# A change to a kernel

A Trainium2 kernel in raw Bass. Each change is traced through the code before it is run; then its result is given, and at the end why.

## The inputs

From the reference program:

~~~python
kernel_name = 'mk_adaln_ffn_d1_seqx_r2_156cc9'
~~~

The reference program's inputs, by name, type and shape:

~~~text
x: float32 [8, 512, 1024]
cond_1: float32 [8, 1]
L0_cond_Wq: float32 [1024, 1024]
L0_cond_Wk: float32 [1024, 1024]
L0_cond_Wv: float32 [1024, 1024]
L0_cond_Wo: float32 [1024, 1024]
L0_ffn_weight: float32 [1024, 1024]
L0_ffn_bias: float32 [1024]
~~~

## The kernel

This version passes the check below. Parts that the changes do not touch are left out, as marked.

~~~python
import concourse.bass as bass
from concourse import mybir
from contextlib import ExitStack
F32 = mybir.dt.float32
F32R = mybir.dt.float32r
BF16 = mybir.dt.bfloat16
ALU = mybir.AluOpType
ACT = mybir.ActivationFunctionType
AX = mybir.AxisListType
P = 128
B, S, D = 8, 512, 1024
DH = 64
KT = D // P
HG = 4
NG = D // DH // HG
EG = HG * DH
# ... lines 17 to 22 left out
MAGIC = 12582912.0
TILES = B * S // P
def due(value):
    return not isinstance(value, int) or value > 0
def apart(eng, passed):
    eng.sem_inc(passed, 1)
def adaln_ffn_kernel(nc, x, xT, cond, wq, wk, wv, wo, wf, bias, out):
# ... lines 30 to 32 left out
    with ExitStack() as ctx:
        def sb(name, shape, dt, scope=ctx):
            return scope.enter_context(nc.sbuf_tensor(name, shape, dt))
        def sem(name):
            return ctx.enter_context(nc.semaphore(name))
# ... lines 38 to 42 left out
        alpha = sb("alpha", [P, 3], F32)
# ... lines 44 to 50 left out
        HALF = D // 2
        CH = KT // 2
# ... lines 53 to 56 left out
        v_tmp = sb("v_tmp", [P, 4, HALF], F32, v_ctx)
        wv_last = sb("wv_last", [P, 3, 2, CH * HALF], F32R, v_ctx)
        xv = sb("xv", [P, 7, 2, CH * P], F32R, v_ctx)
        v_out = sb("v_out", [P, 2, D // DH // 2, 2, DH], F32R, v_ctx)
        v_ctx.close()
        WP = KT * EG
# ... lines 63 to 67 left out
        w_raw_all = sb("w_raw", [P, 2 * WP], F32)
        w_raw = [w_raw_all[:, i * WP:(i + 1) * WP].rearrange("p (k e) -> p k e", e=EG) for i in range(2)]
# ... lines 70 to 98 left out
        proj_ps = [ctx.enter_context(nc.psum_tensor(f"proj_ps{i}", [P, S], F32)) for i in range(2)]
        s_ps = [ctx.enter_context(nc.psum_tensor(f"s_ps{i}", [P, S], F32)) for i in range(2)]
        wf_totals = s_ps[0][:, S - KT:S]
        t_ps = [ctx.enter_context(nc.psum_tensor(f"t_ps{i}", [P, S], F32)) for i in range(2)]
        o_ps = [ctx.enter_context(nc.psum_tensor(f"o_ps{i}", [P, S], F32)) for i in range(2)]
# ... lines 104 to 110 stand in the diff
        x_in = [sem(f"x_in{i}") for i in range(4)]
        x_hi_done = sem("x_hi_done")
        x_lo_done = [sem(f"x_lo_done{i}") for i in range(2)]
# ... lines 114 to 116 left out
        proj_lo_done = sem("proj_lo_done")
# ... lines 118 to 125 left out
        pt_hi_done = sem("pt_hi_done")
        pt_lo_done = sem("pt_lo_done")
        pv_done = sem("pv_done")
# ... lines 129 to 142 stand in the diff
                pe.wait_ge(wqk_lo_done, g * 4 + gi + 1)
            if gi == 0:
                pe.wait_ge(x_lo_done[k % 2], it * (KT // 2) + k // 2 + 1)
            col = slice(n * P, (n + 1) * P)
# ... lines 147 to 149 left out
            for i, (l, r) in enumerate(passes):
                mm = pe.matmul(out, l, r, start=(k == 0 and i == 0), stop=(k == KT - 1 and i == 2))
            if gi == NPROJ - 1:
                mm.then_inc(x_free, 1)
            elif k == KT - 1:
                mm.then_inc(proj_done, 1)
        def proj_ready(eng, it, gi):
            if gi == NPROJ - 1:
                eng.wait_ge(x_free, it * KT + KT)
            else:
                if due(count := it * (NPROJ - 1) + gi + 1):
                    eng.wait_ge(proj_done, count)
        def halves(gi):
            _, blk = groups[gi]
            return [(2 * blk, slice(0, DH), slice(DH, P)), (2 * blk + 1, slice(DH, P), slice(0, DH))]
        def evac_hi(act, it, gi):
            kind, n = groups[gi]
            bank = proj_ps[gi % 2]
            proj_ready(act, it, gi)
            if due(count := (it - 1) * UNITS + (n + 1) * 2 * QT):
                act.wait_ge(s_done, count)
            if kind == "q":
                act.wait_ge(scale_ready, it + 1)
            for head, src, _ in halves(gi):
                if kind == "q":
                    act.activation(q_st[src, head, :], bank[src, :], ACT.Copy,
                                   scale=q_scale[src, 0:1]).then_inc(proj_hi_done, 1)
                else:
                    if head % 2 == 0:
                        if due(count := it * 32):
                            act.wait_ge(k_swapped[n], count)
                    act.activation(k_st[src, head, :], bank[src, :], ACT.Copy).then_inc(proj_hi_done, 1)
        def evac_lo(dve, it, gi):
            kind, n = groups[gi]
            bank = proj_ps[gi % 2]
            for i, (head, src, dst) in enumerate(halves(gi)):
                if due(count := it * NEV + EVAC[gi] - 1 + i):
                    dve.wait_ge(proj_hi_done, count)
                if kind == "q":
                    dve.scalar_tensor_tensor(out=q_st[dst, head, :], in0=bank[src, :], scalar=q_scale[src, 0:1],
                                             in1=q_st[src, head, :].bitcast(F32), op0=ALU.mult,
                                             op1=ALU.subtract).then_inc(proj_lo_done, 1)
                else:
# ... lines 193 to 199 stand in the diff
        def scores(pe, it, u):
            h, qt = divmod(u, QT)
# ... lines 202 to 207 stand in the diff
            q = q_st[:, h, qt * P:(qt + 1) * P]
            pe.matmul(s_ps[u % 2][:, 0:w], q, k_sw[:, h, 0:w], start=True, stop=False)
            pe.matmul(s_ps[u % 2][:, 0:w], q, k_st[:, h, 0:w], start=False, stop=True).then_inc(s_done, 1)
        def mask_max(dve, it, u):
# ... lines 212 to 215 left out
            if due(count := n - 3):
                dve.wait_ge(t_done, count)
            apart(dve, max_may_start)
            dve.tensor_tensor_reduce(prob[:, u % 4, 0:w], s_ps[u % 2][:, 0:w], mask[:, S - w:S], 1.0,
                                     -MASKED, ALU.add, ALU.min, row_min[:, u % 4:u % 4 + 1]).then_inc(max_done, 1)
# ... lines 221 to 230 left out
        def normalise(pool, it, u):
# ... lines 232 to 234 left out
            pool.tensor_tensor(prob[:, u % 4, 0:w], prob[:, u % 4, 0:w],
                               row_inv[:, u % 4:u % 4 + 1].broadcast_to([P, w]), ALU.mult).then_inc(norm_done, 1)
        def transpose(pe, it, u):
# ... lines 238 to 242 left out
            for kb in range(qt + 1):
                mm = pe.transpose(t_ps[u % 2][:, kb * P:(kb + 1) * P], prob[:, u % 4, kb * P:(kb + 1) * P],
                                  ident[:, :])
            mm.then_inc(t_done, 1)
        def pt_view(buf, qt):
            return buf[:, 0:qt + 1, qt * P:(qt + 1) * P]
        def pt_high(act, it, u):
# ... lines 250 to 255 left out
            act.activation(pt_view(pt_hi[h % 2], qt), t_ps[u % 2][:, 0:(qt + 1) * P]
                           .rearrange("p (k q) -> p k q", q=P), ACT.Copy).then_inc(pt_hi_done, 1)
        def pt_low(dve, it, u):
# ... lines 259 to 261 left out
            dve.tensor_tensor(pt_view(pt_lo[h % 2], qt), t_ps[u % 2][:, 0:(qt + 1) * P]
                              .rearrange("p (k q) -> p k q", q=P), pt_view(pt_hi[h % 2], qt).bitcast(F32),
                              ALU.subtract).then_inc(pt_lo_done, 1)
        def times_v(pe, it, h):
# ... lines 266 to 268 left out
            for kb in range(QT):
                q0 = kb * P
                v = v_st[:, kb, h, :]
                for part in (pt_lo, pt_hi):
                    mm = pe.matmul(o_ps[h % 2][:, q0:S], v, part[h % 2][:, kb, q0:S],
                                   start=(kb == 0 and part is pt_lo), stop=(kb == QT - 1 and part is pt_hi))
            mm.then_inc(pv_done, 1)
        def o_lower(act, it, h):
# ... lines 277 to 280 left out
            act.activation(o_low[dst, :], o_ps[h % 2][DH:P, :], ACT.Copy).then_inc(o_low_done, 1)
        def o_add(dve, it, h):
# ... lines 283 to 287 left out
            dve.tensor_tensor(o_sum[h // 2][dst, :], o_ps[h % 2][0:DH, :], o_low[dst, :],
                              ALU.add).then_inc(o_sum_done[h % 2], 1)
        def store_o(sp, it, g, b, blk):
            for parity in range(2):
                sp.wait_ge(o_sum_done[parity], it * NBLK + blk + 2)
            row = g * NBLK + blk
            sp.dma_start(oT[bass.ds(row, 1), :, bass.ds(b, 1), :].rearrange("a p b s -> p (a b s)"), o_sum[blk][:, :]).then_inc(o_out[blk], 16)
        def load_x(sp, it, b):
            for half in x_lo_done:
                if due(count := it * (KT // 2)):
                    sp.wait_ge(half, count)
            for n, arrived in enumerate(x_in):
                ks = slice(n * KT // 4, (n + 1) * KT // 4)
                sp.dma_start(x_raw[:, ks, :], xT[bass.ds(b, 1), :, ks, :].rearrange("a p k s -> p (a k) s"))\
                  .then_inc(arrived, 16)
        def x_high(act, it, k):
            if k % 2 == 0:
                act.wait_ge(x_in[k // 2], (it + 1) * 16)
            if isinstance(it, int) and it == 0:
                act.wait_ge(v_product_done, V_LAST + 3)
            if due(count := (it - 1) * KT + k + 1):
                act.wait_ge(x_free, count)
            act.activation(x_hi[:, k, :], x_raw[:, k, :], ACT.Copy).then_inc(x_hi_done, 1)
        def x_low(eng, it, k):
            if isinstance(it, int) and it == 0:
                eng.wait_ge(v_product_done, V_LAST + 4)
            eng.wait_ge(x_hi_done, it * KT + k + 1)
            eng.tensor_tensor(x_lo[:, k, :], x_raw[:, k, :], x_hi[:, k, :].bitcast(F32),
                              ALU.subtract).then_inc(x_lo_done[k % 2], 1)
        def batch_scale(dve, it, b):
# ... lines 318 to 324 stand in the diff
        def load_v(sp, it, g, b, h):
            if due(count := it * HG - HG + h + 1):
                sp.wait_ge(pv_done, count)
            sp.dma_start(v_st[:, :, h, :].bitcast(F32), v_scr[bass.ds(b, 1), :, :, g, h, :].rearrange("a t p d -> p (a t) d"))\
              .then_inc(v_in[h], 16)
        def load_w(sp, g):
# ... lines 331 to 341 stand in the diff
                eng.tensor_tensor(w_lo[w][:, :, cols], w_raw[w][:, :, cols], w_hi[w][:, :, cols].bitcast(F32),
                                  ALU.subtract).then_inc(wqk_lo_done, 1)
# ... lines 344 to 350 stand in the diff
                    eng.wait_ge(proj_done, it * (NPROJ - 1) + gi + 1)
                eng.activation(w_hi[w][:, :, cols], w_raw[w][:, :, cols], ACT.Copy).then_inc(wqk_hi_done, 1)
        y_ps = [proj_ps, s_ps]
# ... lines 354 to 358 left out
        wf_in = [sem(f"wf_in{i}") for i in range(2)]
        wf_abs_done = sem("wf_abs_done")
        wf_q_done = sem("wf_q_done")
        wf_total = sem("wf_total")
        wf_stored = [sem(f"wf_stored{i}") for i in range(2)]
        wf_q_in = sem("wf_q_in")
        wf_chain = sem("wf_chain")
# ... lines 366 to 388 left out
        def wo_high(act, k):
# ... lines 390 to 394 left out
            act.activation(wo_hi[k], wo_raw[k % 2], ACT.Copy).then_inc(wo_hi_done, 1)
# ... lines 396 to 399 left out
        def load_o(sp, t, p):
# ... lines 401 to 406 left out
            sp.dma_start(o_raw[p].rearrange("p (k s) -> p k s", s=P),
                         oT.rearrange("k p b s -> p k (b s)")[:, :, bass.ds(t * P, P)]).then_inc(o_in[p], 16)
        def o_high(eng, t, p):
            if due(count := (t - p) * 8 + 16):
                eng.wait_ge(o_in[p], count)
            if isinstance(t, int) and t < 2:
                eng.wait_ge(x_free, STEPS * KT)
                eng.activation(o_hi[p], o_raw[p], ACT.Copy).then_inc(o_hi_done, 1)
# ... lines 415 to 419 left out
        def o_low_part(eng, t, p):
            eng.wait_ge(o_hi_done, t + 1)
            eng.tensor_tensor(o_lo[p], o_raw[p], o_hi[p].bitcast(F32), ALU.subtract).then_inc(o_lo_done, 1)
# ... lines 423 to 425 left out
        def attention_out(pe, t, p, half, k):
            first = isinstance(t, int) and t < 2
            if half == 0 and k == 0:
# ... lines 429 to 432 left out
                elif t == 0:
                    pe.wait_ge(proj_lo_done, STEPS * NEV)
# ... lines 435 to 440 left out
            for i, (a, b) in enumerate(((o_lo, wo_hi), (o_hi, wo_lo), (o_hi, wo_hi))):
                mm = pe.matmul(y_ps[p][half][:, :], a[p][:, o], b[k][:, w],
                               start=(k == 0 and i == 0), stop=(k == KT - 1 and i == 2))
            if k == KT - 1:
                mm.then_inc(y_done, 1)
# ... lines 446 to 448 left out
        def quantise(dve, t, p):
# ... lines 450 to 475 left out
            dve.tensor_scalar(y_q[p], y_int[:, :], MAGIC, None, ALU.subtract).then_inc(yq_done, 1)
            dve.tensor_scalar(stats[:, sc:sc + 1], stats[:, sc:sc + 1], alpha[:, 0:1], None, ALU.mult)\
               .then_inc(q_chain, 1)
        def transpose_y(pe, t, p):
# ... lines 480 to 485 left out
            for k in range(KT):
                mm = pe.transpose(yt_ps[:, k * P:(k + 1) * P], y_q[p][:, k * P:(k + 1) * P], identb[:, :])
            mm.then_inc(yt_done, 1)
# ... lines 489 to 494 left out
        def ternary(pe, t, p):
# ... lines 496 to 503 left out
            for half in range(2):
                w = slice(half * HALF, (half + 1) * HALF)
                for k in range(KT):
                    mm = pe.matmul(f_ps[half][:, :], yt_q[:, p, k, :], wf_q[:, k, w],
                                   start=(k == 0), stop=(k == KT - 1))
            mm.then_inc(f_done, 1)
        def load_tile(sp, t, p):
            if isinstance(t, int) and t < 2:
                sp.wait_ge(pv_done, STEPS * HG)
            else:
                if due(count := t - 1):
                    sp.wait_ge(x_bias_done, count)
            sp.dma_start(x_tile[:, p, :], x[bass.ds(t * P, P), :]).then_inc(x_tile_in[p], 16)
        def add_bias(pool, t, p):
            if isinstance(t, int) and t == 0:
                pool.wait_ge(bias_in, 16)
            if due(count := (t - p) * 8 + 16):
                pool.wait_ge(x_tile_in[p], count)
            if due(count := t - 1):
                pool.wait_ge(res_done, count)
            pool.tensor_tensor(x_bias[:, p, :], x_tile[:, p, :], bias_bc[:, :], ALU.add).then_inc(x_bias_done, 1)
        def finish(dve, t, p):
# ... lines 526 to 528 left out
            if due(count := (t - p) * 8 + 1):
                dve.wait_ge(out_done[p], count)
            for half in range(2):
                w = slice(half * HALF, (half + 1) * HALF)
                r = dve.scalar_tensor_tensor(out=res[:, p, w], in0=f_ps[half][:, :],
                                             scalar=stats[:, 3 * p + 2:3 * p + 3], in1=x_bias[:, p, w],
                                             op0=ALU.mult, op1=ALU.add)
            r.then_inc(res_done, 1)
        def store(sp, t, p):
            sp.wait_ge(res_done, t + 1)
            sp.dma_start(out[bass.ds(t * P, P), :], res[:, p, :]).then_inc(out_done[p], 16)
        def pairs(eng, body, end=TILES // 2):
            with eng.Fori(1, end) as i:
# ... lines 542 to 552 stand in the diff
        wv_in = [sem(f"wv_in{i}") for i in range(len(V_PIECES))]
        wv_hi_done = sem("wv_hi_done")
        wv_lo_done = sem("wv_lo_done")
        wv_sum_done = sem("wv_sum_done")
        ws_hi_done = sem("ws_hi_done")
        ws_lo_done = {c: sem(f"ws{c}_lo_done") for c in (S4, S2, S1, S3)}
# ... lines 559 to 564 stand in the diff
        v_ur_done = sem("v_ur_done")
        v_sum_done = sem("v_sum_done")
        v_hi_done = sem("v_hi_done")
        v_lo_done = sem("v_lo_done")
        v_stored = [sem(f"v_stored{i}") for i in range(2)]
        def wv_view(c, part):
            return (wv_first if c < 4 else wv_last)[:, c % 4, part, :].rearrange("p (k e) -> p k e", e=HALF)
        def wv_quad(i, j):
            return wv_raw[:, j * CH:(j + 1) * CH, i * HALF:(i + 1) * HALF]
        def xv_quad(n, i, j):
            return xv_raw[:, n % 2, j, i * CH * P:(i + 1) * CH * P]
        V_TMP_A, V_TMP_U, V_TMP_R, V_TMP_P = range(4)
# ... lines 577 to 589 stand in the diff
                  .then_inc(xv_in[n % 2], 16)
        def load_xv_first(sp, i):
            for j in range(2):
                sp.dma_start(xv_quad(0, i, j).rearrange("p (k s) -> p k s", s=P),
                             xT[0, :, i * CH:(i + 1) * CH, 2 * j * P:(2 * j + 1) * P]).then_inc(xv_first_in[i], 16)
        def load_wv(sp, i):
            for k in range(*V_PIECES[i]):
# ... lines 597 to 603 stand in the diff
        def wv_split(eng, k, low):
            for i, c in enumerate((A11, A21_PLAIN) if k < CH else (A12, A22)):
                raw = wv_raw[:, k, i * HALF:(i + 1) * HALF]
                if low:
                    eng.wait_ge(wv_hi_done, 2 * k + i + 1)
                    eng.tensor_tensor(wv_view(c, 1)[:, k % CH, :], raw, wv_view(c, 0)[:, k % CH, :].bitcast(F32),
                                      ALU.subtract).then_inc(wv_lo_done, 1)
                else:
                    eng.activation(wv_view(c, 0)[:, k % CH, :], raw, ACT.Copy).then_inc(wv_hi_done, 1)
        WV_SUM_PLACE = {S1: (1, 1), S3: (1, 0), S2: (0, 0), S4: (0, 1)}
        WV_SUM_COUNT = {S1: 1, S3: 2, S2: 3, S4: 4}
        WS_HI_COUNT = {S4: 1, S2: 2, S1: 3, S3: 4}
        def wv_sums(dve):
            a11, a12, a21, a22 = wv_quad(0, 0), wv_quad(0, 1), wv_quad(1, 0), wv_quad(1, 1)
            dve.wait_ge(wv_lo_done, 2 * KT)
            dve.tensor_tensor(a22, a21, a22, ALU.add).then_inc(wv_sum_done, 1)
            dve.tensor_tensor(a21, a11, a21, ALU.subtract).then_inc(wv_sum_done, 1)
            dve.wait_ge(wv_sum_done, 2)
            dve.tensor_tensor(a11, a22, a11, ALU.subtract).then_inc(wv_sum_done, 1)
            dve.wait_ge(wv_sum_done, 3)
            dve.tensor_tensor(a12, a12, a11, ALU.subtract).then_inc(wv_sum_done, 1)
# ... lines 625 to 651 stand in the diff
                                  ALU.subtract).then_inc(xv_lo_done, 1)
# ... lines 653 to 670 stand in the diff
            pool.wait_ge(xv_lo_done, base + B22 + 1)
            pool.wait_ge(xv_sum_done, done + 2)
            pool.tensor_tensor(b22, b22, b11, ALU.subtract).then_inc(xv_sum_done, 1)
# ... lines 674 to 709 stand in the diff
                pe.wait_ge(v_copy_done, done + 1)
            elif c == S1:
                bank = bank_z
                pe.wait_ge(v_sum_done, done + 1)
            elif c == S3:
                bank = bank_x[n % 2]
                pe.wait_ge(v_copy_done, done + 2)
            else:
                bank = bank_z
                pe.wait_ge(v_copy_done, done + 3)
            for k in range(CH):
                ks = slice(k * P, (k + 1) * P)
                for m, (xp, wp) in enumerate(((1, 0), (0, 1), (0, 0))):
                    mm = pe.matmul(bank[:, :], xv[:, c, xp, ks], wv_view(c, wp)[:, k, :],
                                   start=(k == 0 and m == 0 and c not in (S2, S3)), stop=(k == CH - 1 and m == 2),
                                   skip_group_check=(c in (S2, S3)))
# ... lines 726 to 764 stand in the diff
        def v_low(dve, n, q):
            dve.wait_ge(v_hi_done, 4 * n + q + 1)
            dve.tensor_tensor(v_out[:, q % 2, :, 1, :], v_source(n, q), v_out[:, q % 2, :, 0, :].bitcast(F32),
# ... lines 768 to 774 stand in the diff
            sp.dma_start(wf_tmp[n % 2], wf[:, n % KT, :]).then_inc(wf_in[n % 2], 16)
        def wf_abs(act, k):
            act.wait_ge(wf_in[k % 2], (k // 2 + 1) * 16)
            act.activation(wf_tmp[k % 2], wf_tmp[k % 2], ACT.Abs, accum_out=wf_sums[:, k:k + 1])\
               .then_inc(wf_abs_done, 1)
        def wf_add_partitions(pe):
            pe.wait_ge(wf_abs_done, KT)
            pe.wait_ge(v_lo_done, 4)
            pe.matmul(wf_totals, ones[:, :], wf_sums[:, :], start=True, stop=True).then_inc(wf_total, 1)
        def wf_scale(dve):
            dve.wait_ge(wf_total, 1)
            dve.tensor_reduce(alpha[:, 2:3], wf_totals, AX.X, ALU.add).then_inc(wf_chain, 1)
            dve.wait_ge(wf_chain, 1)
            dve.tensor_scalar(alpha[:, 0:1], alpha[:, 2:3], 1.0 / (D * D), EPS, ALU.mult, ALU.max)\
               .then_inc(wf_chain, 1)
# ... lines 790 to 805 stand in the diff
        def load_wf_q(sp):
            sp.wait_ge(wqk_lo_done, 4 * NG)
            sp.dma_start(wf_q, wf_scr).then_inc(wf_q_in, 16)
        def v_sp(sp):
# ... lines 810 to 813 left out
                load_wv(sp, i)
            load_xv(sp, 1)
            sp.dma_start(cond_bc[:, :], cond.rearrange("b a -> a b").broadcast_to([P, B])).then_inc(cond_in, 16)
# ... lines 817 to 828 stand in the diff
                    load_wf(sp, 1)
                    load_w(sp, 0)
                if WF_ABS_FROM <= n < WF_ABS_FROM + KT // 2:
                    for k in range(2):
                        load_wf(sp, 2 * (n - WF_ABS_FROM) + 2 + k)
                if WF_FROM <= n < WF_FROM + KT:
                    k = n - WF_FROM
# ... lines 836 to 848 stand in the diff
                v_product(pe, n, S4)
                v_product(pe, n, A12)
                v_product(pe, n, S2)
                v_product(pe, n, S1)
                v_product(pe, n, S3)
                v_product(pe, n, A22)
        def v_act(act):
# ... lines 856 to 883 stand in the diff
                    for gi in range(4):
                        split_w_qk(act, -1, 0, gi, False)
                xv_split(act, n + 1, B22, False)
                xv_split(act, n + 1, B21, False)
                v_high(act, n, 0)
                v_copy(act, n, V_TMP_U)
                if n == PAIRS - 1:
                    for k in range(KT):
                        x_high(act, 0, k)
                xv_split(act, n + 1, T2, False)
                v_copy(act, n, V_TMP_R)
                xv_split(act, n + 1, T1, False)
                xv_split(act, n + 1, T3, False)
                v_high(act, n, 1)
                v_high(act, n, 2)
                v_copy(act, n, V_TMP_P)
                xv_split(act, n + 1, T4, False)
                v_high(act, n, 3)
                if WF_ABS_FROM <= n < WF_ABS_FROM + KT // 2:
                    for k in range(2):
                        wf_abs(act, 2 * (n - WF_ABS_FROM) + k)
# ... lines 905 to 934 stand in the diff
                    split_w_qk(dve, -1, 0, 1, True)
# ... lines 936 to 941 stand in the diff
                    split_w_qk(dve, -1, 0, 3, True)
# ... lines 943 to 948 stand in the diff
                if n == PAIRS - 1:
                    x_low(dve, 0, 4)
                    x_low(dve, 0, 6)
                v_low(dve, n, 1)
                v_low(dve, n, 2)
# ... lines 954 to 966 stand in the diff
                v_ur(pool, n)
            for k in range(3, KT, 2):
# ... lines 969 to 983 left out
        def pe_step(pe, old, now, nxt, qk_for=None, late_for=None, last=False):
            o, n, g = old and old[0], now and now[0], now and now[1]
            def J(gi, *ks):
                if now:
                    for k in ks:
                        project(pe, n, g, gi, k)
            def S(u):
                if u >= 6 and old:
                    scores(pe, o, u)
                elif u < 6 and now:
# ... lines 994 to 1045 left out
            J(2, 2, 3)
            YY(6)
            S(15)
            T(12)
            J(2, 4, 5)
            if not old:
                pe.wait_ge(v_sum_done, 4 * (PAIRS - 1))
            S(0)
            T(13)
            YY(7)
            PV(2)
            J(2, 6)
            S(1)
# ... lines 1059 to 1077 left out
        def act_step(act, old, now, nxt, qk_for=None, late_for=None, last=False):
            o, n, x = old and old[0], now and now[0], nxt and nxt[0]
# ... lines 1080 to 1172 left out
        def dve_step(dve, old, now, nxt, qk_for=None, late_for=None, last=False):
            o, n, x = old and old[0], now and now[0], nxt and nxt[0]
            ending = last and not now
            def M(u):
                if u >= 6 and old:
                    mask_max(dve, o, u)
                elif u < 6 and now:
                    mask_max(dve, n, u)
            def I(u):
                if u >= 5 and old:
                    invert(dve, o, u)
                elif u < 5 and now:
                    invert(dve, n, u)
            def L(u):
                if u >= 2 and old:
                    pt_low(dve, o, u)
                elif u < 2 and now:
# ... lines 1190 to 1196 left out
            def X(*ks):
                if nxt:
                    for k in ks:
# ... lines 1200 to 1202 left out
                    split_w_qk(dve, n, qk_for, gi, True)
            def WO(k):
                if ending:
# ... lines 1206 to 1211 stand in the diff
            if now and old:
                x_low(dve, n, 6)
            WO(2)
# ... lines 1215 to 1258 left out
            OA(2)
            if ending:
                quantise(dve, 0, 0)
# ... lines 1262 to 1269 stand in the diff
            L(15)
            X(0)
            I(2)
# ... lines 1273 to 1287 left out
        def pool_step(pool, old, now, nxt, qk_for=None, late_for=None, last=False):
            o, n, x = old and old[0], now and now[0], nxt and nxt[0]
# ... lines 1290 to 1306 left out
        def sp_step(sp, old, now, nxt, qk_for=None, late_for=None, last=False):
# ... lines 1308 to 1336 left out
            if now and not old:
                for slot in v_stored:
                    sp.wait_ge(slot, PAIRS * 2 * 16)
# ... lines 1340 to 1352 left out
        def _(sp):
# ... lines 1354 to 1366 left out
            for blk in range(NBLK):
                sp.wait_ge(o_out[blk], STEPS * 16 + 1)
# ... lines 1369 to 1413 left out
        def _(pool):
# ... lines 1415 to 1423 left out
            pool.affine_select(out=mask[:, S - P:S], in_=mask[:, S - P:S], compare_op=ALU.is_ge, fill=-MASKED,
                               base=0, pattern=[[-1, P]], channel_multiplier=1).then_inc(fills, 1)
# ... lines 1426 to 1458 left out
~~~

## The check

Each version is built for the chip and then run in the instruction-level simulator with its race detector on. The run must end, and the outputs must be finite and agree with the reference within bounds. A version can fail by a data race, a semaphore race, a deadlock, NaN or inf, wrong values, a read of memory that it has not written, or a refusal by the build. The simulator fills memory that was never written with NaN and refuses most reads of bytes that still belong to an earlier tile.

## Change 1, to the kernel above

~~~diff
--- before.py
+++ after.py
@@ -104,7 +104,7 @@
         const_ready = sem("const_ready")
         cond_in = sem("cond_in")
         scale_ready = sem("scale_ready")
-        w_in = [sem(f"w{n}_in") for n in "qk"]
+        w_in = [sem(f"w{n}_in") for n in "kq"]
         v_in = [sem(f"v_in{h}") for h in range(HG)]
         wqk_hi_done = sem("wqk_hi_done")
         wqk_lo_done = sem("wqk_lo_done")
@@ -129,14 +129,14 @@
         o_low_done = sem("o_low_done")
         o_sum_done = [sem(f"o_sum_done{i}") for i in range(2)]
         o_out = [sem(f"o_out{i}") for i in range(NBLK)]
-        groups = [("q", 0), ("k", 0), ("q", 1), ("k", 1)]
+        groups = [("k", 0), ("q", 0), ("k", 1), ("q", 1)]
         NPROJ = len(groups)
         EVAC = [2, 4, 6, 8]
         NEV = EVAC[-1]
         def project(pe, it, g, gi, k):
             kind, n = groups[gi]
             bank = proj_ps[gi % 2]
-            w = "qkv".index(kind)
+            w = "kq".index(kind)
             if k == 0:
                 if due(count := it * NEV + (EVAC[gi - 2] if gi >= 2 else EVAC[gi + NPROJ - 2] - NEV)):
                     pe.wait_ge(proj_lo_done, count)
@@ -193,7 +193,7 @@
                     dve.tensor_tensor(k_st[dst, head, :], bank[src, :], k_st[src, head, :].bitcast(F32),
                                       ALU.subtract).then_inc(proj_lo_done, 1)
         def swap_k(sp, it, blk):
-            sp.wait_ge(proj_lo_done, it * NEV + EVAC[2 * blk + 1])
+            sp.wait_ge(proj_lo_done, it * NEV + EVAC[2 * blk])
             heads = slice(2 * blk, 2 * blk + 2)
             sp.dma_start(k_sw[0:DH, heads, :].bitcast(F32), k_st[DH:P, heads, :].bitcast(F32)).then_inc(k_swapped[blk], 16)
             sp.dma_start(k_sw[DH:P, heads, :].bitcast(F32), k_st[0:DH, heads, :].bitcast(F32)).then_inc(k_swapped[blk], 16)
@@ -202,6 +202,7 @@
             n = it * UNITS + u
             if u % (2 * QT) == 0:
                 pe.wait_ge(k_swapped[h // 2], (it + 1) * 32)
+                pe.wait_ge(proj_lo_done, it * NEV + EVAC[h // 2 * 2 + 1])
             if due(count := n - 1):
                 pe.wait_ge(max_done, count)
             w = (qt + 1) * P
@@ -318,7 +319,7 @@
             if isinstance(it, int) and it == 0:
                 dve.wait_ge(cond_in, 16)
             else:
-                if due(count := (it - 1) * NEV + EVAC[2]):
+                if due(count := (it - 1) * NEV + EVAC[3]):
                     dve.wait_ge(proj_lo_done, count)
             dve.tensor_scalar(q_scale[:, 0:1], cond_bc[:, bass.ds(b, 1)], 4.0, -float(DH) ** -0.5,
                               ALU.min, ALU.mult).then_inc(scale_ready, 1)
@@ -331,11 +332,11 @@
             if due(count := 4 * g):
                 sp.wait_ge(wqk_lo_done, count)
             for n in range(2):
-                sp.dma_start(w_raw[n][:, :, :], (wq, wk)[n][bass.ds(g, 1), :, :, :]
+                sp.dma_start(w_raw[n][:, :, :], (wk, wq)[n][bass.ds(g, 1), :, :, :]
                              .rearrange("a p k e -> p (a k) e")).then_inc(w_in[n], 16)
         def split_w_qk(eng, it, g, gi, low):
             kind, blk = groups[gi]
-            w = "qkv".index(kind)
+            w = "kq".index(kind)
             cols = slice(blk * P, (blk + 1) * P)
             if low:
                 eng.wait_ge(wqk_hi_done, g * 4 + gi + 1)
@@ -344,7 +345,7 @@
             else:
                 eng.wait_ge(w_in[w], (g + 1) * 16)
                 if isinstance(it, int) and it < 0:
-                    eng.wait_ge(v_product_done, V_LAST + (1 if kind == "q" else 2))
+                    eng.wait_ge(v_product_done, V_LAST + w + 1)
                 elif gi == NPROJ - 1:
                     eng.wait_ge(x_free, it * KT + KT)
                 else:
@@ -542,11 +543,12 @@
                 for p in range(2):
                     body(i * 2 + p, p)
         PAIRS = TILES // 2
-        V_LAST = 7 * (PAIRS - 2)
+        PLAIN = 2
+        V_LAST = 7 * (PAIRS - PLAIN - 1)
         A11, S4, A12, S2, S1, S3, A22 = range(7)
         B11, B22, B21, T2, T1, T3, T4 = range(7)
         A21_PLAIN = S3
-        B_PLAIN = [[T2, T1], [T3, T4]]
+        B_PLAIN = [[[T2, T1], [T3, T4]], [[B11, B21], [B22, T2]]]
         V_PIECES = [(0, 1), (1, 2), (2, 4), (4, 6), (6, 8)]
         xv_in = [sem(f"xv_in{i}") for i in range(2)]
         xv_first_in = [sem(f"xv_first_in{i}") for i in range(2)]
@@ -559,6 +561,7 @@
         xv_hi_done = sem("xv_hi_done")
         xv_lo_done = sem("xv_lo_done")
         xv_sum_done = sem("xv_sum_done")
+        v_half_done = sem("v_half_done")
         v_plain_done = sem("v_plain_done")
         v_product_done = sem("v_product_done")
         v_copy_done = sem("v_copy_done")
@@ -577,13 +580,14 @@
         bank_x, bank_w, bank_z = o_ps, t_ps[0], t_ps[1]
         V_RESULT = [(0, 0, V_TMP_A), (1, 1, V_TMP_R), (1, 0, V_TMP_U), (0, 1, V_TMP_P)]
         V_RESULT_PLAIN = [(0, 0), (0, 1), (1, 0), (1, 1)]
-        def plain_bank(j, i):
-            return (s_ps, proj_ps)[j][i]
+        PLAIN_BANKS = [s_ps + proj_ps, [bank_x[0], bank_w, bank_z, bank_x[1]]]
+        def xv_count(n):
+            return 4 * n if n < PLAIN else 4 * PLAIN + 7 * (n - PLAIN)
+        def v_first(n):
+            return 4 * (n - PLAIN)
         def load_xv(sp, n):
-            if n == 2:
-                sp.wait_ge(xv_lo_done, 4)
-            elif n > 2:
-                sp.wait_ge(xv_lo_done, 4 + 7 * (n - 2))
+            if n >= 2:
+                sp.wait_ge(xv_lo_done, xv_count(n - 1))
             for j in range(2):
                 t = (n % 2 + 2 * j) * P
                 sp.dma_start(xv_raw[:, n % 2, j, :].rearrange("p (k s) -> p k s", s=P), xT[n // 2, :, :, t:t + P])\
@@ -597,7 +601,7 @@
                 sp.dma_start(wv_raw[:, k, :].rearrange("p (g e) -> p g e", e=EG), wv[:, :, k, :].rearrange("g p e -> p g e"))\
                   .then_inc(wv_in[i], 16)
         def store_v(sp, n, q):
-            j, i = V_RESULT_PLAIN[q] if n == 0 else V_RESULT[q][:2]
+            j, i = V_RESULT_PLAIN[q] if n < PLAIN else V_RESULT[q][:2]
             sp.wait_ge(v_lo_done, 4 * n + q + 1)
             sp.dma_start(v_scr[n // 2, n % 2 + 2 * j, :, 2 * i:2 * i + 2, :, :].rearrange("p g h d -> p (g h d)"),
                          v_out[:, q % 2, :, :, :].rearrange("p h a d -> p (h a d)").bitcast(F32)).then_inc(v_stored[q % 2], 16)
@@ -625,27 +629,32 @@
         def ws_high(act, c):
             act.wait_ge(wv_sum_done, WV_SUM_COUNT[c])
             if c == A21_PLAIN:
-                act.wait_ge(v_plain_done, 4)
+                act.wait_ge(v_plain_done, 4 * PLAIN)
             act.activation(wv_view(c, 0), wv_quad(*WV_SUM_PLACE[c]), ACT.Copy).then_inc(ws_hi_done, 1)
         def ws_low(eng, c):
             eng.wait_ge(ws_hi_done, WS_HI_COUNT[c])
             eng.tensor_tensor(wv_view(c, 1), wv_quad(*WV_SUM_PLACE[c]), wv_view(c, 0).bitcast(F32),
                               ALU.subtract).then_inc(ws_lo_done[c], 1)
         XV_PLACE = [(0, 0), (1, 1), (1, 0), (1, 1), (0, 0), (0, 1), (1, 0)]
-        def xv_split_plain(eng, i, j, low):
-            c = B_PLAIN[i][j]
-            n = 2 * i + j
+        def xv_split_plain(eng, p, i, j, low):
+            c = B_PLAIN[p][i][j]
+            n = 4 * p + (2 * i + j if p == 0 else i + 2 * j)
             if low:
                 eng.wait_ge(xv_hi_done, n + 1)
-                eng.tensor_tensor(xv[:, c, 1, :], xv_quad(0, i, j), xv[:, c, 0, :].bitcast(F32),
+                eng.tensor_tensor(xv[:, c, 1, :], xv_quad(p, i, j), xv[:, c, 0, :].bitcast(F32),
                                   ALU.subtract).then_inc(xv_lo_done, 1)
+                return
+            if p == 0:
+                eng.wait_ge(xv_first_in[i], 32)
             else:
-                eng.wait_ge(xv_first_in[i], 32)
-                eng.activation(xv[:, c, 0, :], xv_quad(0, i, j), ACT.Copy).then_inc(xv_hi_done, 1)
+                eng.wait_ge(xv_in[1], 32)
+                if c == T2:
+                    eng.wait_ge(v_half_done, 1)
+            eng.activation(xv[:, c, 0, :], xv_quad(p, i, j), ACT.Copy).then_inc(xv_hi_done, 1)
         def xv_split(eng, n, c, low):
             if n >= PAIRS:
                 return
-            count = 4 + 7 * (n - 1) + c
+            count = xv_count(n) + c
             if low:
                 eng.wait_ge(xv_hi_done, count + 1)
                 eng.tensor_tensor(xv[:, c, 1, :], xv_quad(n, *XV_PLACE[c]), xv[:, c, 0, :].bitcast(F32),
@@ -653,18 +662,22 @@
                 return
             if c == 0:
                 eng.wait_ge(xv_in[n % 2], (n + 1) // 2 * 32)
-            if n > 1:
-                eng.wait_ge(v_product_done, 7 * (n - 2) + c + 1)
-            elif c == T2:
+            if n > PLAIN:
+                eng.wait_ge(v_product_done, 7 * (n - PLAIN - 1) + c + 1)
+            elif c in (B11, B22):
+                eng.wait_ge(v_half_done, 2)
+            elif c in (B21, T2):
+                eng.wait_ge(v_plain_done, 4 * PLAIN)
+            else:
                 eng.wait_ge(v_plain_done, 4)
             if c >= T2:
-                eng.wait_ge(xv_sum_done, 4 * (n - 1) + {T1: 1, T3: 2, T2: 3, T4: 4}[c])
+                eng.wait_ge(xv_sum_done, v_first(n) + {T1: 1, T3: 2, T2: 3, T4: 4}[c])
             eng.activation(xv[:, c, 0, :], xv_quad(n, *XV_PLACE[c]), ACT.Copy).then_inc(xv_hi_done, 1)
         def xv_sums(pool, n):
             if n >= PAIRS:
                 return
             b11, b12, b21, b22 = xv_quad(n, 0, 0), xv_quad(n, 0, 1), xv_quad(n, 1, 0), xv_quad(n, 1, 1)
-            base, done = 4 + 7 * (n - 1), 4 * (n - 1)
+            base, done = xv_count(n), v_first(n)
             pool.wait_ge(xv_lo_done, base + B11 + 1)
             pool.tensor_tensor(b11, b12, b11, ALU.subtract).then_inc(xv_sum_done, 1)
             pool.tensor_tensor(b12, b22, b12, ALU.subtract).then_inc(xv_sum_done, 1)
@@ -674,36 +687,55 @@
             pool.wait_ge(xv_lo_done, base + B21 + 1)
             pool.wait_ge(xv_sum_done, done + 3)
             pool.tensor_tensor(b21, b21, b22, ALU.subtract).then_inc(xv_sum_done, 1)
+        def v_plain_slice(pe, p, j, i, k):
+            c, a = B_PLAIN[p][k // CH][j], (A11, A21_PLAIN, A12, A22)[2 * (k // CH) + i]
+            ks = slice(k % CH * P, (k % CH + 1) * P)
+            for m, (xp, wp) in enumerate(((1, 0), (0, 1), (0, 0))):
+                mm = pe.matmul(PLAIN_BANKS[p][2 * j + i][:, :], xv[:, c, xp, ks], wv_view(a, wp)[:, k % CH, :],
+                               start=(k == 0 and m == 0), stop=(k == KT - 1 and m == 2))
+            return mm
         def v_plain(pe):
             for k in range(KT):
                 pe.wait_ge(wv_lo_done, 2 * k + 2)
                 if k % CH == 0:
                     pe.wait_ge(xv_lo_done, 2 * (k // CH) + 2)
-                ks = slice(k % CH * P, (k % CH + 1) * P)
                 for j in range(2):
-                    c = B_PLAIN[k // CH][j]
-                    for i, a in enumerate((A11, A21_PLAIN) if k < CH else (A12, A22)):
-                        for m, (xp, wp) in enumerate(((1, 0), (0, 1), (0, 0))):
-                            mm = pe.matmul(plain_bank(j, i)[:, :], xv[:, c, xp, ks], wv_view(a, wp)[:, k % CH, :],
-                                           start=(k == 0 and m == 0), stop=(k == KT - 1 and m == 2))
+                    for i in range(2):
+                        mm = v_plain_slice(pe, 0, j, i, k)
                         if k == KT - 1:
                             mm.then_inc(v_plain_done, 1)
+                if k == CH - 1:
+                    mm.then_inc(v_half_done, 1)
+            for j in range(2):
+                pe.wait_ge(xv_lo_done, 4 + 2 * j + 2)
+                for i in range(2):
+                    for k in range(KT):
+                        mm = v_plain_slice(pe, 1, j, i, k)
+                    mm.then_inc(v_plain_done, 1)
+                if j == 0:
+                    pe.nop().then_inc(v_half_done, 1)
         def v_product(pe, n, c):
-            done = 4 * (n - 1)
-            pe.wait_ge(xv_lo_done, 4 + 7 * (n - 1) + c + 1)
-            if n == 1 and c in ws_lo_done:
+            done = v_first(n)
+            pe.wait_ge(xv_lo_done, xv_count(n) + c + 1)
+            if n == PLAIN and c in ws_lo_done:
                 pe.wait_ge(ws_lo_done[c], 1)
             if c == A11:
                 bank = bank_x[n % 2]
-                if due(count := done - 4):
-                    pe.wait_ge(v_sum_done, count)
+                if n < PLAIN + 2:
+                    pe.wait_ge(v_lo_done, 4 + (1 if n % 2 == 0 else 4))
+                else:
+                    pe.wait_ge(v_sum_done, done - 4)
             elif c == S4:
                 bank = bank_w
-                if due(count := done - 1):
-                    pe.wait_ge(v_sum_done, count)
+                if n == PLAIN:
+                    pe.wait_ge(v_lo_done, 4 + 2)
+                else:
+                    pe.wait_ge(v_sum_done, done - 1)
             elif c == A12:
                 bank = bank_z
-                if due(done):
+                if n == PLAIN:
+                    pe.wait_ge(v_lo_done, 4 + 3)
+                else:
                     pe.wait_ge(v_copy_done, done)
             elif c == S2:
                 bank = bank_x[n % 2]
@@ -726,39 +758,39 @@
             mm.then_inc(v_product_done, 1)
         def v_copy(act, n, which):
             c, bank = [(A11, bank_x[n % 2]), (S2, bank_x[n % 2]), (S1, bank_z), (A22, bank_z)][which]
-            act.wait_ge(v_product_done, 7 * (n - 1) + c + 1)
-            if n > 1:
+            act.wait_ge(v_product_done, 7 * (n - PLAIN) + c + 1)
+            if n > PLAIN:
                 act.wait_ge(v_lo_done, 4 * (n - 1) + {V_TMP_A: 1, V_TMP_R: 2, V_TMP_U: 3, V_TMP_P: 4}[which])
             act.activation(v_tmp[:, which, :], bank[:, :], ACT.Copy).then_inc(v_copy_done, 1)
         def v_sum(dve, n, q):
             place = V_RESULT[q][2]
             if q == 0:
                 bank = bank_z
-                dve.wait_ge(v_product_done, 7 * (n - 1) + A12 + 1)
-                dve.wait_ge(v_copy_done, 4 * (n - 1) + 1)
+                dve.wait_ge(v_product_done, 7 * (n - PLAIN) + A12 + 1)
+                dve.wait_ge(v_copy_done, v_first(n) + 1)
             elif q == 1:
                 bank = bank_x[n % 2]
-                dve.wait_ge(v_product_done, 7 * (n - 1) + S3 + 1)
-                dve.wait_ge(v_ur_done, n)
+                dve.wait_ge(v_product_done, 7 * (n - PLAIN) + S3 + 1)
+                dve.wait_ge(v_ur_done, n - PLAIN + 1)
             elif q == 2:
                 bank = bank_w
-                dve.wait_ge(v_ur_done, n)
+                dve.wait_ge(v_ur_done, n - PLAIN + 1)
             else:
                 bank = bank_x[n % 2]
-                dve.wait_ge(v_copy_done, 4 * n)
+                dve.wait_ge(v_copy_done, v_first(n) + 4)
             dve.tensor_tensor(v_tmp[:, place, :], bank[:, :], v_tmp[:, place, :], ALU.add).then_inc(v_sum_done, 1)
         def v_ur(pool, n):
-            pool.wait_ge(v_copy_done, 4 * (n - 1) + 3)
+            pool.wait_ge(v_copy_done, v_first(n) + 3)
             pool.tensor_tensor(v_tmp[:, V_TMP_U, :], v_tmp[:, V_TMP_U, :], v_tmp[:, V_TMP_R, :], ALU.add)\
                 .then_inc(v_ur_done, 1)
         def v_source(n, q):
-            src = plain_bank(*V_RESULT_PLAIN[q])[:, :] if n == 0 else v_tmp[:, V_RESULT[q][2], :]
+            src = PLAIN_BANKS[n][q][:, :] if n < PLAIN else v_tmp[:, V_RESULT[q][2], :]
             return src.rearrange("p (h d) -> p h d", d=DH)
         def v_high(act, n, q):
-            if n == 0:
-                act.wait_ge(v_plain_done, q + 1)
+            if n < PLAIN:
+                act.wait_ge(v_plain_done, 4 * n + q + 1)
             else:
-                act.wait_ge(v_sum_done, 4 * (n - 1) + q + 1)
+                act.wait_ge(v_sum_done, v_first(n) + q + 1)
             if due(count := (2 * n + q // 2) * 16):
                 act.wait_ge(v_stored[q % 2], count)
             act.activation(v_out[:, q % 2, :, 0, :], v_source(n, q), ACT.Copy).then_inc(v_hi_done, 1)
@@ -768,7 +800,7 @@
                               ALU.subtract).then_inc(v_lo_done, 1)
         wf_tmp = [x_raw_all[:, i * D:(i + 1) * D] for i in range(2)]
         wf_out = [x_raw_all[:, 2 * D + i * D // 2:2 * D + (i + 1) * D // 2].bitcast(BF16) for i in range(2)]
-        WF_ABS_FROM, WF_FROM = 2, 6
+        WF_ABS_FROM, WF_FROM = 3, 7
         def load_wf(sp, n):
             if n >= 2:
                 sp.wait_ge(*((wf_abs_done, n - 1) if n < KT + 2 else (wf_q_done, n - 1 - KT)))
@@ -790,16 +822,21 @@
             dve.wait_ge(wf_chain, 2)
             dve.reciprocal(alpha[:, 1:2], alpha[:, 0:1]).then_inc(wf_chain, 1)
             dve.wait_ge(wf_chain, 3)
-        def wf_ternary(dve, k):
+        def wf_ternary(dve, k, part):
+            if not 0 <= k < KT:
+                return
             raw = wf_tmp[k % 2]
-            dve.wait_ge(wf_in[k % 2], ((KT + k) // 2 + 1) * 16)
-            if k >= 2:
-                dve.wait_ge(wf_stored[k % 2], k // 2 * 16)
-            dve.tensor_scalar(raw, raw, alpha[:, 1:2], MAGIC, ALU.mult, ALU.add).then_inc(wf_chain, 1)
-            dve.wait_ge(wf_chain, 4 + 2 * k)
-            dve.tensor_scalar(raw, raw, MAGIC, 1.0, ALU.subtract, ALU.min).then_inc(wf_chain, 1)
-            dve.wait_ge(wf_chain, 5 + 2 * k)
-            dve.tensor_scalar(wf_out[k % 2], raw, -1.0, None, ALU.max).then_inc(wf_q_done, 1)
+            if part == 0:
+                dve.wait_ge(wf_in[k % 2], ((KT + k) // 2 + 1) * 16)
+                if k >= 2:
+                    dve.wait_ge(wf_stored[k % 2], k // 2 * 16)
+                dve.tensor_scalar(raw, raw, alpha[:, 1:2], MAGIC, ALU.mult, ALU.add).then_inc(wf_chain, 1)
+            elif part == 1:
+                dve.wait_ge(wf_chain, 4 + 2 * k)
+                dve.tensor_scalar(raw, raw, MAGIC, 1.0, ALU.subtract, ALU.min).then_inc(wf_chain, 1)
+            else:
+                dve.wait_ge(wf_chain, 5 + 2 * k)
+                dve.tensor_scalar(wf_out[k % 2], raw, -1.0, None, ALU.max).then_inc(wf_q_done, 1)
         def store_wf(sp, k):
             sp.wait_ge(wf_q_done, k + 1)
             sp.dma_start(wf_scr[:, k, :], wf_out[k % 2]).then_inc(wf_stored[k % 2], 16)
@@ -817,12 +854,15 @@
             load_xv(sp, 2)
             for q in range(4):
                 store_v(sp, 0, q)
-            for n in range(1, PAIRS):
+            load_xv(sp, 3)
+            for q in range(4):
+                store_v(sp, 1, q)
+            for n in range(PLAIN, PAIRS):
                 if n + 2 < PAIRS:
                     load_xv(sp, n + 2)
                 for q in range(4):
                     store_v(sp, n, q)
-                if n == 1:
+                if n == PLAIN:
                     for c in (S4, S2, S1, S3):
                         sp.wait_ge(ws_lo_done[c], 1)
                     load_wf(sp, 0)
@@ -836,13 +876,13 @@
                     store_wf(sp, k)
                     if k + 2 < KT:
                         load_wf(sp, KT + k + 2)
-                if n == WF_FROM + KT:
+                if n == min(WF_FROM + KT, PAIRS - 1):
                     for slot in wf_stored:
                         sp.wait_ge(slot, KT // 2 * 16)
                     load_x(sp, 0, 0)
         def v_pe(pe):
             v_plain(pe)
-            for n in range(1, PAIRS):
+            for n in range(PLAIN, PAIRS):
                 v_product(pe, n, A11)
                 if n == WF_FROM:
                     wf_add_partitions(pe)
@@ -856,28 +896,36 @@
             load_wv(act, 0)
             for i, (k0, k1) in enumerate(V_PIECES):
                 if i == 0:
-                    xv_split_plain(act, 0, 0, False)
-                    xv_split_plain(act, 0, 1, False)
+                    xv_split_plain(act, 0, 0, 0, False)
+                    xv_split_plain(act, 0, 0, 1, False)
                 if i == 2:
-                    xv_split_plain(act, 1, 0, False)
-                    xv_split_plain(act, 1, 1, False)
+                    xv_split_plain(act, 0, 1, 0, False)
+                    xv_split_plain(act, 0, 1, 1, False)
                 act.wait_ge(wv_in[i], 16 * (k1 - k0))
                 for k in range(k0, k1):
                     wv_split(act, k, False)
-            xv_split(act, 1, B11, False)
-            xv_split(act, 1, B22, False)
-            xv_split(act, 1, B21, False)
+            xv_split_plain(act, 1, 0, 0, False)
+            xv_split_plain(act, 1, 1, 0, False)
+            xv_split_plain(act, 1, 0, 1, False)
+            xv_split_plain(act, 1, 1, 1, False)
+            for q in range(4):
+                v_high(act, 0, q)
             ws_high(act, S4)
             ws_high(act, S2)
             ws_high(act, S1)
-            xv_split(act, 1, T2, False)
-            xv_split(act, 1, T1, False)
+            xv_split(act, 2, B11, False)
+            xv_split(act, 2, B22, False)
+            for q in range(2):
+                v_high(act, 1, q)
+            xv_split(act, 2, B21, False)
+            xv_split(act, 2, T2, False)
+            v_high(act, 1, 2)
+            xv_split(act, 2, T1, False)
             ws_high(act, S3)
-            xv_split(act, 1, T3, False)
-            xv_split(act, 1, T4, False)
-            for q in range(4):
-                v_high(act, 0, q)
-            for n in range(1, PAIRS):
+            v_high(act, 1, 3)
+            xv_split(act, 2, T3, False)
+            xv_split(act, 2, T4, False)
+            for n in range(PLAIN, PAIRS):
                 v_copy(act, n, V_TMP_A)
                 xv_split(act, n + 1, B11, False)
                 if n == PAIRS - 1:
@@ -905,30 +953,41 @@
         def v_dve(dve):
             for i, (k0, k1) in enumerate(V_PIECES):
                 if i == 0:
-                    xv_split_plain(dve, 0, 0, True)
-                    xv_split_plain(dve, 0, 1, True)
+                    xv_split_plain(dve, 0, 0, 0, True)
+                    xv_split_plain(dve, 0, 0, 1, True)
                 if i == 2:
-                    xv_split_plain(dve, 1, 0, True)
-                    xv_split_plain(dve, 1, 1, True)
+                    xv_split_plain(dve, 0, 1, 0, True)
+                    xv_split_plain(dve, 0, 1, 1, True)
                 for k in range(k0, k1):
                     wv_split(dve, k, True)
-            xv_split(dve, 1, B11, True)
-            xv_split(dve, 1, B22, True)
-            xv_split(dve, 1, B21, True)
+            xv_split_plain(dve, 1, 0, 0, True)
+            xv_split_plain(dve, 1, 1, 0, True)
+            xv_split_plain(dve, 1, 0, 1, True)
+            xv_split_plain(dve, 1, 1, 1, True)
             wv_sums(dve)
+            for q in range(4):
+                v_low(dve, 0, q)
             ws_low(dve, S4)
             ws_low(dve, S2)
-            xv_split(dve, 1, T2, True)
             ws_low(dve, S1)
-            xv_split(dve, 1, T1, True)
+            xv_split(dve, 2, B11, True)
+            xv_split(dve, 2, B22, True)
+            for q in range(2):
+                v_low(dve, 1, q)
+            xv_split(dve, 2, B21, True)
+            xv_split(dve, 2, T2, True)
+            v_low(dve, 1, 2)
+            xv_split(dve, 2, T1, True)
             ws_low(dve, S3)
-            xv_split(dve, 1, T3, True)
-            xv_split(dve, 1, T4, True)
-            for q in range(4):
-                v_low(dve, 0, q)
-            for n in range(1, PAIRS):
+            v_low(dve, 1, 3)
+            xv_split(dve, 2, T3, True)
+            xv_split(dve, 2, T4, True)
+            for n in range(PLAIN, PAIRS):
                 xv_split(dve, n + 1, B11, True)
                 xv_split(dve, n + 1, B22, True)
+                if n == WF_FROM:
+                    wf_scale(dve)
+                wf_ternary(dve, n - WF_FROM, 0)
                 if n == PAIRS - 1:
                     batch_scale(dve, 0, 0)
                     split_w_qk(dve, -1, 0, 0, True)
@@ -936,6 +995,7 @@
                 v_sum(dve, n, 0)
                 xv_split(dve, n + 1, B21, True)
                 v_low(dve, n, 0)
+                wf_ternary(dve, n - WF_FROM, 1)
                 xv_split(dve, n + 1, T2, True)
                 if n == PAIRS - 1:
                     split_w_qk(dve, -1, 0, 2, True)
@@ -943,6 +1003,7 @@
                     x_low(dve, 0, 0)
                     x_low(dve, 0, 2)
                 xv_split(dve, n + 1, T1, True)
+                wf_ternary(dve, n - WF_FROM, 2)
                 v_sum(dve, n, 1)
                 v_sum(dve, n, 2)
                 xv_split(dve, n + 1, T3, True)
@@ -954,13 +1015,9 @@
                 v_sum(dve, n, 3)
                 xv_split(dve, n + 1, T4, True)
                 v_low(dve, n, 3)
-                if n == WF_FROM:
-                    wf_scale(dve)
-                if WF_FROM <= n < WF_FROM + KT:
-                    wf_ternary(dve, n - WF_FROM)
         def v_pool(pool):
-            xv_sums(pool, 1)
-            for n in range(1, PAIRS):
+            xv_sums(pool, PLAIN)
+            for n in range(PLAIN, PAIRS):
                 xv_sums(pool, n + 1)
                 if n == PAIRS - 1:
                     x_low(pool, 0, 1)
@@ -1206,6 +1263,8 @@
                     wo_low(dve, k)
             if old:
                 evac_lo(dve, o, 3)
+                if now:
+                    batch_scale(dve, n, now[2])
             L(2)
             I(5)
             M(6)
@@ -1262,8 +1321,6 @@
             M(1)
             L(14)
             V(2)
-            if nxt:
-                batch_scale(dve, *nxt)
             I(1)
             M(2)
             W(1)
~~~

### Trace

1. The hunks in order.
 - `w_in`, `groups`, `"kq".index`, `load_w`, `split_w_qk`: K groups come before Q groups, with w_raw and w_hi slots 0 = k, 1 = q.
 - `swap_k` waits at `EVAC[2 * blk]`. `scores` gains a `proj_lo_done` wait. `batch_scale` waits at `EVAC[3]` and its call moves behind `evac_lo(dve, o, 3)`.
 - `PLAIN = 2`, `V_LAST`, `B_PLAIN`, `PLAIN_BANKS`, `xv_count`, `v_first`: two token pairs become plain products. The second uses o_ps[0], t_ps[0], t_ps[1], o_ps[1].
 - `v_half_done` is new, with a matmul increment and a `pe.nop()` increment.
 - `load_xv`, `xv_split`, `xv_sums`, `v_product`, `v_copy`, `v_sum`, `v_ur`, `v_high`: counts are rebased on `n - PLAIN`.
 - `WF_FROM` 6→7, `WF_ABS_FROM` 2→3; `wf_ternary` is cut into three parts.
 - The v_sp, v_pe, v_act, v_dve and v_pool loops start at `PLAIN`.

2. Group order. Does any score read q_st or k_sw too early? For h = 0 the new wait is `EVAC[1]` = 4, which covers k0 and q0. For h = 2 it is `EVAC[3]` = 8, which covers k1 and q1. `swap_k` at blk 0 waits for 2 and at blk 1 for 6, each just after the K evacuation. A rewrite of k_st waits for `k_swapped[n]` at `it * 32`, and a rewrite of k_sw follows an evacuation that already waited for `s_done`. Those four counts close it.

3. Scale. Does the moved `batch_scale` overwrite q_scale while it is being read? Its last readers are the evacuations at gi = 3. `evac_lo(dve, o, 3)` waits for the ScalarE increments, and `batch_scale` then waits for (it-1)*8+8 on `proj_lo_done`. ScalarE's next q group waits for `scale_ready` at it+1, and step 0 is fed by `batch_scale(dve, 0, 0)` in `v_dve`. No overlap. The layout of `now` is left out, so `now[2]` as b is consistent with the printed code but not provable.

4. Second plain pair, data. The split numbering at p = 1 is 4 + i + 2j: calls (0,0), (1,0), (0,1), (1,1) give 4, 5, 6, 7, the issue order. PE waits for 6 at j = 0 and 8 at j = 1, which match. Slot T2 was read by pair 0's first half; its rewrite waits for `v_half_done` 1, placed on the last matmul of k = 3. `load_xv(3)` waits for `xv_count(2)` = 8 before overwriting raw slot 1, and `load_xv(4)` waits for 15 = 8 + 7. `xv_in` for n = 2, 3, 4 needs 32, 64, 64, which matches loads {2}, {1,3}, {2,4}.

5. Second plain pair, banks. q = 0..3 are o_ps[0], t_ps[0], t_ps[1], o_ps[1]. At n = 2, A11 waits for `v_lo_done` 5, S4 for 6, A12 for 7. At n = 3, A11 on o_ps[1] waits for 8. At n = 4, A11 waits for `v_sum_done` 4, all of n = 2's sums. Each reader has finished.

6. The nop. `pe.nop().then_inc(v_half_done, 1)` supplies the second count, and `xv_split` at n = 2 for B11 and B22 waits for `v_half_done` 2 before ScalarE rewrites slots the j = 0 matmuls read. The Trainium skill's PSUM page states that a nop is a sequencer instruction whose increment can fire while an earlier matmul is still in flight. ScalarE's preceding waits reach only `v_plain_done` 4, through `v_high(act, 0, 3)`, while these matmuls carry 5 and 6. On that statement the order is missing, a possible data race; whether the simulator models a nop so is not shown.

7. Early deadlock. Does `v_high(act, 0, 2)` stall? It needs `v_stored[0]` 16, from `store_v(sp, 0, 0)`, which needs `v_lo_done` 1. VectorE reaches `v_low(0, 0)` after the pair-1 splits and `wv_sums`, neither of which needs anything ScalarE issues after that point. `v_high(act, 1, 2)` needs 48, which is `store_v(1, 0)`, after `load_xv(3)` at count 8. The start proceeds.

8. WF. n = 3..6 give abs for k = 0..7; n = 7..14 give ternary k = 0..7; n = 15 gives k = 8, which returns. `min(15, 15)` puts `load_x` at n = 15, after all stores. Chain counts 4 + 2k and 5 + 2k still match.

9. Totals read after the phase. TILES = 8*512/128 = 32 and PAIRS = 16. `v_stored` wants PAIRS*2*16 = 512 per slot; all 16 pairs still store two results per slot, so 512 arrive. `V_LAST` = 7*13 = 91 agrees with 7*(15-2) products before the last pair.

10. `v_sum_done` is also read after the phase: `pe_step` has `if not old:` then `pe.wait_ge(v_sum_done, 4 * (PAIRS - 1))`, ahead of `S(0)`. That asks for 60, and no hunk touches it. The one printed increment is at the end of `v_sum`, reached four times per trip of `for n in range(PLAIN, PAIRS)` in `v_dve`. Before, n = 1..15 gave 15*4 = 60. Now n = 2..15 gives 14*4 = 56; pair 1 goes through `v_high`/`v_low` from PSUM and never calls `v_sum`.

11. Could four more arrive? The semaphore belongs to the v phase, whose loop is shown rewritten; v_high, v_low and v_copy increment other names. The first `pe_step` has no old, so PE meets the wait at 56. `S(0)` never issues, `s_done` stays at zero, and VectorE's first mask and everything behind it wait for ever.

12. Weighing. The missing four counts stop every schedule. The nop order in step 6 is met earlier in time, but it depends on how the detector regards a nop's increment. The stale constant needs no such condition, so the forecast is a hang in the first attention step, with a data race on xv as the lesser possibility.

Verdict before the run: it deadlocks (chance of passing: 3 in 100).

### Result

The version failed with a semaphore race.

~~~text
SemaphoreRace: PE (I-1211) increments semaphore 190:v_half_done from 1 to 2 and is not ordered after Activation (I-6727)'s wait for it >= 1, which can be met by PE (I-1108) (incremented it to 1) and also by this update: on hardware the wait may pass after either.
~~~

## Trying a fix

Step 6 found it: I-1211 is the nop, I-1108 the k = 3 matmul, I-6727 the T2 wait. `v_plain_done` 6 already marks the j = 0 reads complete. Step 10's 60 becomes 56. `load_x` behind `store_v(15, 1)` also deadlocks `x_high`; n = 14 cures that.

~~~diff
--- before.py
+++ after.py
@@ -666,5 +666,5 @@
                 eng.wait_ge(v_product_done, 7 * (n - PLAIN - 1) + c + 1)
             elif c in (B11, B22):
-                eng.wait_ge(v_half_done, 2)
+                eng.wait_ge(v_plain_done, 4 + 2)
             elif c in (B21, T2):
                 eng.wait_ge(v_plain_done, 4 * PLAIN)
@@ -713,6 +713,4 @@
                         mm = v_plain_slice(pe, 1, j, i, k)
                     mm.then_inc(v_plain_done, 1)
-                if j == 0:
-                    pe.nop().then_inc(v_half_done, 1)
         def v_product(pe, n, c):
             done = v_first(n)
@@ -877,5 +875,5 @@
                     if k + 2 < KT:
                         load_wf(sp, KT + k + 2)
-                if n == min(WF_FROM + KT, PAIRS - 1):
+                if n == WF_FROM + KT - 1:
                     for slot in wf_stored:
                         sp.wait_ge(slot, KT // 2 * 16)
@@ -1107,5 +1105,5 @@
             J(2, 4, 5)
             if not old:
-                pe.wait_ge(v_sum_done, 4 * (PAIRS - 1))
+                pe.wait_ge(v_sum_done, 4 * (PAIRS - PLAIN))
             S(0)
             T(13)
~~~

`v_half_done` keeps one matmul increment, and count 6 of `v_plain_done` comes from the last j = 0 matmul, so both the message and the xv overwrite are answered. PE's wait becomes 56, which 14 pairs supply. At n = 14 `store_wf` for k = 7 precedes `load_x`, so ScalarE gets its data before pair 15's stores. Left-out attention steps may still clash with the new group order or `now[2]`; that is the main risk. Chance of passing: 82 in 100.

The patched version passed the check.

The pass confirms the three repairs together; none was tested alone, and the patched version was not run on a chip. It cures the race: the nop is gone, and B11 and B22 wait for a count carried by the last j = 0 matmul. No overlap or part of the change is given up. Neither the 56 against 60 nor the `load_x` deadlock was seen in a run; both rest on the printed code.

## Why change 1 failed

For a wait for at least a count, an increment that it did not count is safe when ordered after the wait, or after the increments that the wait counted. The nop was ordered after neither. PE needs only `xv_lo_done` 6 to reach it, from the first two pair-1 splits, while ScalarE's T2 wait stands at the fourth; and by the Trainium skill's PSUM page a nop's increment can fire while earlier matmuls are in flight.

`v_plain_done` also takes several counts on PE, but all on matmuls, which complete in order. Before the change the T2 rewrite waited for `v_plain_done` 4, and `v_half_done` did not exist.

By that page a chip could be harmed: the wait for 2 could pass early and ScalarE rewrite slots still being read (not run). For the wait for 1, 96 matmuls lie between the updates, so harm there is less likely.

The second rule: a wait on a total must ask for no more than its increments supply.

The trace in hindsight. Step 6 found the right line, but asked only who waits for 2. Step 4 had closed the T2 wait with "placed on the last matmul of k = 3", without asking whether the second update could also meet `eng.wait_ge(v_half_done, 1)`. Comparing `xv_lo_done` 6 with the fourth split's 8 would have shown that the nop is not ordered after that wait, and step 6's own point about the nop that it is not ordered after the counted matmul either. Step 12 then ranked this below a hang met much later.

That hang is real arithmetic, 56 against 60, and the patched version removes it with `4 * (PAIRS - PLAIN)`. It was not run.

Step 8 was false in closing `min(15, 15)`. At n = 15, `load_x` follows `store_v(sp, 15, 1)`, which needs `v_high(act, 15, 1)`; ScalarE issues that only after `x_high(act, 0, k)`, which waits for `load_x`. This deadlock (not run) comes before the one in step 11. The patched version issues `load_x` at the end of n = 14, after the last `store_wf`.

To carry over. When a change adds a second increment to a semaphore, check for every wait on its lower counts that the new increment is ordered after the wait, or after the increments that the wait counts. A PE increment put on a `nop` is not ordered with the completion of the matmuls before it, unless PE has waited for that completion or drained in between.
